# A change to a kernel

A Trainium2 kernel in raw Bass. Each change is traced through the code before it is run; then its result is given, and at the end why.

## The inputs

From the reference program:

~~~python
kernel_name = 'mk_xattn_ffn_d1_seqx_r2_1e09b0'
~~~

The reference program's inputs, by name, type and shape:

~~~text
x: float32 [32, 512, 512]
ctx_1024: float32 [32, 512, 512]
L0_xattn_igate_w: float32 [8, 1536]
L0_xattn_igate_b: float32 [8]
L0_xattn_fgate_w: float32 [8, 1536]
L0_xattn_fgate_b: float32 [8]
L0_xattn_out_w: float32 [512]
L0_ffn_attn_mask: bool [2048, 2048]
L0_ffn_Wg: float32 [512, 16]
L0_ffn_Wq: float32 [16, 512, 64]
L0_ffn_bq: float32 [16, 64]
L0_ffn_Wkv: float32 [16, 512, 128]
L0_ffn_bkv: float32 [16, 128]
L0_ffn_Wo: float32 [16, 64, 512]
L0_ffn_bo: float32 [512]
L0_ffn_ln_g: float32 [512]
L0_ffn_ln_b: float32 [512]
~~~

## The kernel

This version passes the check below. Parts that the changes do not touch are left out, as marked.

~~~python
from contextlib import ExitStack
import concourse.bass as bass
from concourse import mybir
ALU = mybir.AluOpType
ACT = mybir.ActivationFunctionType
AX = mybir.AxisListType
F32 = mybir.dt.float32
BF16 = mybir.dt.bfloat16
P = 128
MASKED = -1.0e30
LOWEST = -3.0e38
LN_EPS = 1e-5
# ... lines 13 to 35 left out
    base = 3 * G - (G + 3) // 4
# ... lines 37 to 39 left out
def after(eng, sem, value):
    if value > 0:
        eng.wait_ge(sem, value)
def recurrence_stage(nc, scope, nb, args, x1_dram, keep):
    x, ctx, consts, gate_w, gate_b, out_w, wg = args
    logits_all, rstd_all = keep
    S, E = x.shape[1:]
    NC, KC, NH = S // P, E // P, 8
    DH = E // NH
    V = DH + 1
    NE = logits_all.shape[2]
# ... lines 51 to 54 left out
    XR, CR, TR, HR, VR, NR = 20, 14, 9, 3, 3, 4
    steps = range(-AHEAD, CHUNKS + BEHIND)
    order = Rings(steps, CHUNKS)
    def sb(name, shape, dt=F32):
        return scope.enter_context(nc.sbuf_tensor("rec_" + name, shape, dt))
    def psum(name):
        return scope.enter_context(nc.psum_tensor("rec_" + name, [P, 4 * P], F32))
    def sem(name):
        return scope.enter_context(nc.semaphore("rec_" + name))
# ... lines 64 to 80 left out
    ident = sb("ident", [P, P])
    triu = sb("triu", [P, P])
    ones = sb("ones", [P, P])
# ... lines 84 to 115 left out
    rows = [sb(f"rows{p}", [P, S], BF16) for p in range(2)]
# ... lines 117 to 131 left out
    o_ps = [psum(f"o_ps{e}") for e in range(2)]
# ... lines 133 to 135 left out
    x_in = [sem(f"x_in{i}") for i in range(8)]
    c_in = [sem(f"c_in{i}") for i in range(8)]
    x1_st = [sem(f"x1_st{i}") for i in range(4)]
    const_in, setup, link_s, mean_set, means = sem("const_in"), sem("setup"), sem("setup_link"), sem("mean_set"), sem("means")
    pool_set = sem("pool_set")
# ... lines 141 to 146 left out
    part0, rest0, part1, rin_done = sem("part0"), sem("rest0"), sem("part1"), sem("rin_done")
# ... lines 148 to 150 left out
    o_full, o_read, u_full, st_done = sem("o_full"), sem("o_read"), sem("u_full"), sem("st_done")
# ... lines 152 to 166 left out
        for dst, src in ((ident[:], consts[0]), (triu[:], consts[1]), (ones[:], consts[2]), (gw_in[:], gate_w),
                         (gbias[:], gate_b), (w8[:], out_w), (wr[:], wg),
                         (kt[:].rearrange("p t k s -> p (t k s)")[:, 0:16 * P], consts[4:20].rearrange("n p f -> p n f")),
                         (qt[:].rearrange("p t k s -> p (t k s)")[:, 0:5 * P], consts[20:25].rearrange("n p f -> p n f"))):
# ... lines 171 to 286 left out
    def _(pe):
# ... lines 288 to 308 left out
        def gate_group(key):
# ... lines 310 to 327 left out
            elif kind == "g_rows":
                small(pe, sm_read, ("cumsum", n))
                for c in range(NC):
                    mm = nc.tensor.transpose(sm_ps[0:NH, c * P:(c + 1) * P], gm[:, 0, c, :], ident[:])
            elif kind == "m_columns":
# ... lines 333 to 335 left out
                mm = nc.tensor.matmul(sm_ps[:, NC * NH:2 * NC * NH], ones[0:NH, :], mend[:].rearrange("p c h -> p (c h)"),
                                      start=True, stop=True)
            elif kind == "rows":
                pe.wait_ge(rin_done, n + 1)
                o = sm_ps[0:64, 0:256].bitcast(BF16)
                for c in range(NC):
                    mm = nc.tensor.transpose(o[:, c * P:(c + 1) * P], rin[:, c].rearrange("p a b h -> p (a b h)"),
                                             ident_bf[:])
            elif kind == "router":
                pe.wait_ge(tp_read, order.transposed["x1", NC * n + NC - 1])
                for k in range(KC):
                    for c in range(NC):
                        mm = nc.tensor.matmul(sm_ps[32 * c:32 * c + 32, 0:P], wrc[:, k, :], yt[:, c, k, :],
                                              start=(k == 0), stop=(k == KC - 1))
            elif kind == "logits":
                mm = nc.tensor.transpose(sm_ps[:, 0:P], lsb[:], ident[:])
            mm.then_inc(sm_full, 1)
        def scores(g):
# ... lines 354 to 356 left out
            for k in range(KC):
                for e in range(2):
                    r = slice(DH * e, DH * (e + 1))
                    mm = nc.tensor.matmul(s_ps[e][:, k * P:(k + 1) * P], kt[r, t, k, :], qt[r, t, k, :],
                                          start=True, stop=True)
            mm.then_inc(s_full, 1)
        def log_inter(G):
# ... lines 364 to 367 left out
            for k in range(KC):
                o = l_ps[:, k * P:(k + 1) * P]
                nc.tensor.matmul(o, sel_q[:, 0, k, :], src[:, c * P:(c + 1) * P], start=(k == 0), stop=False)
                mm = nc.tensor.matmul(o, sel_q[:, 1, k, :], src[:, c * P - 1:c * P].broadcast_to([P, P]),
                                      start=False, stop=(k == KC - 1))
            mm.then_inc(l_full, 1)
        def log_decay(G, e):
# ... lines 375 to 377 left out
            cols = rows[n % 2][:, c * P:(c + 1) * P]
            nc.tensor.matmul(l_ps[:], ident_bf[:], mask_bf[:].rearrange("p k s -> p (k s)"), start=True, stop=False)
            nc.tensor.matmul(l_ps[:], cols, sel_g[:, e].rearrange("p k s -> p (k s)"), start=False, stop=False)
            for k in range(KC):
                mm = nc.tensor.matmul(l_ps[:, k * P:(k + 1) * P], sel_m[:, e, k, :], cols, start=False, stop=(k == KC - 1))
            mm.then_inc(l_full, 1)
        def products(g):
# ... lines 385 to 396 left out
            for e in range(2):
                pe.wait_ge(c_done, 2 * g + e + 1)
                for k in range(KC):
                    for s in range(0, P, DH):
                        mm = nc.tensor.matmul(o_ps[e][s:s + DH, k * V:(k + 1) * V], cmat[e][:, k, s:s + DH],
# ... lines 402 to 404 left out
        def updates(g):
            pe.wait_ge(kw_done, outer(g))
            after(pe, st_done, outer(g) - 1)
            for k in range(KC):
                for e in range(2):
                    h = 2 * k + e
                    mm = nc.tensor.matmul(u_ps[DH * e:DH * (e + 1), k * V:(k + 1) * V], kw[:, outer(g) % 2, h, :],
# ... lines 412 to 444 left out
    def _(act):
# ... lines 446 to 448 left out
        def put(dst, kind, G, scale=1.0):
# ... lines 450 to 470 left out
        def decay(g):
            after(act, st_done, outer(g - 1))
            act.wait_ge(l_read, log_at(g, "inter"))
            for k in range(KC):
                ins = nc.scalar.activation(decayed[:, k, :], state[:, k, :], ACT.Copy, scale=em[g % 2][:, k, P - 1:P])
# ... lines 476 to 519 left out
        def normalise(G):
# ... lines 521 to 523 left out
            nc.scalar.activation(xh[:, G % HR, :], xr[:, G % XR, :], ACT.Identity, bias=xrn[:, G % 4, 1:2],
                                 scale=xrn[:, G % 4, 0:1]).then_inc(x_hat, 1)
# ... lines 526 to 577 left out
    def _(dve):
        vec = nc.vector
        k = [0]
        def link(ins):
            k[0] += 1
            ins.then_inc(link_s, 1)
            dve.wait_ge(link_s, k[0])
        raw = kt[:].rearrange("p t k s -> p (t k s)")
        more = qt[:].rearrange("p t k s -> p (t k s)")
# ... lines 587 to 610 left out
        def weigh(g, e):
# ... lines 612 to 615 left out
            vec.tensor_tensor(cmat[e][:].rearrange("p k s -> p (k s)"), s_ps[e][:],
                              dmat[e][:].rearrange("p k s -> p (k s)"), ALU.mult).then_inc(c_done, 1)
        def inter_queries(G):
            dve.wait_ge(l_read, log_at(G, "inter"))
            if G >= 2:
                dve.wait_ge(o_full, G - 1)
            vec.tensor_tensor(qe[G % 2][:], qt[:, G % TR], em[G % 2][:], ALU.mult).then_inc(qe_done, 1)
        def advance(g):
# ... lines 624 to 628 left out
            else:
                dve.wait_ge(dec_done, 2 * (g // 4) + c)
                vec.tensor_tensor(state[:], decayed[:], up, ALU.add).then_inc(st_done, 1)
# ... lines 632 to 637 left out
        def variances(G):
            dve.wait_ge(sq_done, G + 1)
            after(dve, harg_done, G - 1)
            vec.tensor_reduce(ssum[:, G % 2], sq[:], AX.X, ALU.add).then_inc(ssum_done, 1)
        def head_norm(G):
            dve.wait_ge(hrs_done, G + 1)
            after(dve, x1_done, G - 1)
            vec.tensor_tensor(hn[G % 2][:], num[:, G % NR, :, 0:DH],
                              hrs[:, G % 2].unsqueeze(2).broadcast_to([P, NH, DH]), ALU.mult).then_inc(hn_done, 1)
        def input_moments(G):
            dve.wait_ge(x_in[G % 8], 16 * (G // 8 + 1))
            if G >= 4:
                dve.wait_ge(x_rs, G // 2 - 1)
            vec.bn_stats(xstat[:, G % 2, :], xr[:, G % XR, :]).then_inc(x_link, 1)
# ... lines 652 to 658 left out
        def residual(G):
            x1 = xr[:, G % XR, :]
            dve.wait_ge(hw_done, G + 1)
            vec.tensor_tensor(x1, x1, hn[G % 2][:].rearrange("p h d -> p (h d)"), ALU.add).then_inc(x1_done, 1)
        def token_moments(G):
# ... lines 664 to 666 left out
            vec.bn_stats(ystat[:, G % 2, :], xr[:, G % XR, :]).then_inc(y_link, 1)
            dve.wait_ge(y_link, G + 1)
            vec.bn_aggr(yagg[:, G % (2 * NC), :], ystat[:, G % 2, :]).then_inc(y_var, 1)
        flat = "p c h -> p (c h)"
        def gate_step(key):
# ... lines 672 to 674 left out
            if kind == "gates":
                vec.tensor_scalar(gsb[:], sm_ps[:, 0:P], gbias[:, 0:1], None, ALU.add).then_inc(sm_read, 1)
# ... lines 677 to 679 left out
            elif kind == "cumsum":
                vec.tensor_copy(cums[:].rearrange(flat), sm_ps[:, 0:NC * NH])
                after(dve, rest0, n)
                vec.tensor_tensor(gm[:, 0], gates[p][:, :, 0:NH], sm_ps[:, 0:NC * NH].rearrange("p (c h) -> p c h", c=NC),
                                  ALU.add).then_inc(sm_read, 1)
            elif kind == "g_rows":
# ... lines 686 to 688 left out
                vec.tensor_tensor(mend[:], mrow[:, P - 1::P].unsqueeze(2).broadcast_to([NH, NC, NH]),
                                  ident[0:NH, 0:NH].unsqueeze(1).broadcast_to([NH, NC, NH]), ALU.mult).then_inc(mend_done, 1)
            elif kind == "m_columns":
# ... lines 692 to 694 left out
                vec.tensor_scalar(gm[:, 1], mcol[:, 0], -1.0, None, ALU.mult).then_inc(negm_done, 1)
                vec.tensor_tensor(exarg[:, 0], gm[:, 0], mcol[:, 1], ALU.subtract)
                vec.tensor_tensor(exarg[:, 1], cums[:], mcol[:, 0], ALU.subtract).then_inc(sm_read, 1)
            elif kind == "rows":
                vec.tensor_copy(rows[p][0:64, :], sm_ps[0:64, 0:256].bitcast(BF16)).then_inc(sm_read, 1)
# ... lines 700 to 736 left out
class Shapes:
    def __init__(self, NB, S, E, NE, DH):
        self.NB, self.S, self.E, self.NE, self.DH = NB, S, E, NE, DH
# ... lines 740 to 742 left out
        self.NC = S // P
        self.T = P // self.G
        self.KC = E // P
        assert self.PK == NB and self.TOP == 2 and self.T % 8 == 0
def expert_stage(nc, scope, z, keep, x1_dram, wqkv, bqkv, wo_in, vecs, consts, tables, gather, prepared, vall, att):
# ... lines 748 to 758 stand in the diff
        return scope.enter_context(nc.psum_tensor("exp_" + name, [P, 4 * P], F32))
    def sem(name):
        return scope.enter_context(nc.semaphore("exp_" + name))
    iotab = sb("iotab", [P, NI])
    peak = sb("peak", [P, NB])
    total = sb("total", [P, NB])
    eq = sb("eq", [P, NE, NB])
    left = sb("left", [P, NE, NB])
    m1 = sb("m1", [P, NE])
    first = sb("first", [P, NE])
    second = sb("second", [P, NE])
# ... lines 770 to 777 stand in the diff
    wm = sb("w_means", [P, NE, W3])
    xg = [sb(f"x1_rows{r}", [P, 2, z.E]) for r in range(RING)]
# ... lines 780 to 789 stand in the diff
    mxb = sb("mxb", [K, P])
    tot = sb("tot", [P, K])
    rec = sb("rec", [P, K])
    t_ps = [[psum(f"t_ps{b}{i}") for i in range(2)] for b in range(2)]
    q_ps = [psum(f"q_ps{b}") for b in range(2)]
    m_ps = [psum(f"m_ps{b}") for b in range(2)]
# ... lines 796 to 808 stand in the diff
    x1_rows = x1_dram.rearrange("n s e -> (n s) e")
    @block.sync
    def _(sp):
        def weights(g):
            sp.dma_start(w[:, 4 * g:4 * g + 4], wqkv[:, 4 * g:4 * g + 4]).then_inc(w_in[g], 16)
        weights(0)
        sp.dma_start(iotab[:], consts[26, :, 0:NI]).then_inc(const_in, 16)
        sp.dma_start(ident[:], consts[0]).then_inc(const_in, 16)
        sp.dma_start(tokid[:], consts[25]).then_inc(const_in, 16)
        weights(1)
        sp.dma_start(bias[:], bqkv).then_inc(b_in, 16)
        sp.wait_ge(rows_in[1], 32)
# ... lines 821 to 832 stand in the diff
        def fetch(m):
            c, h = divmod(m, NE)
            if h == 0:
# ... lines 836 to 856 left out
    def _(pe):
        pe.wait_ge(mean_set, 1)
        def weight_means(h):
# ... lines 860 to 862 left out
            for k in range(KC):
                mm = nc.tensor.matmul(m_ps[h % 2][:, 0:W3], mean[:], w[:, h, k, :], start=(k == 0), stop=(k == KC - 1))
            mm.then_inc(mean_full, 1)
        def transposes(m):
# ... lines 867 to 869 left out
            for i in range(2):
                for k in range(KC):
                    mm = nc.tensor.transpose(t_ps[m % 2][i][:, k * P:(k + 1) * P], xg[m % RING][:, i, k * P:(k + 1) * P],
                                             ident[:])
            mm.then_inc(transposed, 1)
        def projections(m):
# ... lines 876 to 879 left out
                pe.wait_ge(q_read, m - 1)
            for i in range(2):
                for k in range(KC):
# ... lines 883 to 893 stand in the diff
        pe.wait_ge(const_in, 48)
        for m in range(UNITS + 1):
            if m < UNITS:
# ... lines 897 to 917 stand in the diff
        pe.wait_ge(max_done, 1)
        nc.tensor.transpose(m_ps[0][0:K, 0:P], mx[:], ident[:]).then_inc(max_full, 1)
        pe.wait_ge(peak_done, 1)
        nc.tensor.matmul(m_ps[1][:, 0:K], mxb[:], ident[0:K, 0:K], start=True, stop=True).then_inc(peak_full, 1)
# ... lines 922 to 925 left out
    def _(act):
# ... lines 927 to 929 left out
        def copy_means(h):
            act.wait_ge(mean_full, h + 1)
            nc.scalar.activation(wm[:, h, :], m_ps[h % 2][:, 0:W3], ACT.Copy).then_inc(mean_read, 1)
        def evict(m):
            act.wait_ge(transposed, m + 1)
            if m >= 2:
                act.wait_ge(q_full, m - 1)
# ... lines 937 to 951 stand in the diff
        for m in range(UNITS):
            c, h = divmod(m, NE)
            evict(m)
            if m + EARLY < NE:
# ... lines 956 to 965 stand in the diff
    def _(dve):
        vec = nc.vector
        n = [0]
        def link(ins):
            n[0] += 1
            ins.then_inc(link_s, 1)
            dve.wait_ge(link_s, n[0])
# ... lines 973 to 979 stand in the diff
            link(vec.tensor_tensor(eq[:], eq[:], iota, ALU.mult))
        def route(c, part):
            probs = probs_all[:, c]
            by_token = probs.rearrange("p h b -> p b h")
            rstd = rstd_all[:, c].unsqueeze(1).broadcast_to(full)
# ... lines 985 to 1011 left out
            elif part == 9:
                link(vec.tensor_reduce(second[:], eq[:], AX.X, ALU.min))
                vec.tensor_tensor(idx[:, c, :, 0], first[:], second[:], ALU.min).then_inc(idx_done, 1)
                vec.tensor_tensor(idx[:, c, :, 1], first[:], second[:], ALU.max).then_inc(idx_done, 1)
# ... lines 1016 to 1030 left out
        def read(m):
# ... lines 1032 to 1035 left out
            for i in range(2):
                rs = rsel[:, c, h, i:i + 1]
                vec.scalar_tensor_tensor(vall[:, c, h, i, :], q_ps[m % 2][:, i * W3 + 2 * DH:(i + 1) * W3], rs,
                                         bias[:, h, 2 * DH:], ALU.mult, ALU.add)
                ins = vec.scalar_tensor_tensor(qk[m % 4][:, i, :], q_ps[m % 2][:, i * W3:i * W3 + 2 * DH], rs,
                                               bias[:, h, 0:2 * DH], ALU.mult, ALU.add)
            ins.then_inc(q_read, 1)
        def logits(m):
# ... lines 1044 to 1068 stand in the diff
        centre(1)
        for part_no in range(10, 14):
            route(0, part_no)
        dve.wait_ge(b_in, 16)
        for m in range(UNITS):
            c, h = divmod(m, NE)
            if m + 2 < NE:
                centre(m + 2)
            read(m)
            if m:
# ... lines 1079 to 1087 stand in the diff
                link(vec.tensor_tensor(var[:], var[:], var[:], ALU.mult))
            if m == 47:
# ... lines 1090 to 1114 stand in the diff
        dve.wait_ge(max_full, 1)
        link(vec.tensor_reduce(mx1[:], m_ps[0][0:K, 0:P], AX.X, ALU.max))
        vec.tensor_scalar(mxb[:], ones[0:K, :], mx1[:, 0:1], None, ALU.mult).then_inc(peak_done, 1)
# ... lines 1118 to 1120 left out
        dve.wait_ge(sum_full, 1)
        link(vec.tensor_reduce(tot[:], t_ps[0][0][:, 0:NC * K].rearrange("p (c k) -> p k c", c=NC), AX.X, ALU.add))
        link(vec.reciprocal(rec[:], tot[:]))
# ... lines 1124 to 1172 stand in the diff
            r = H % XR
# ... lines 1174 to 1213 stand in the diff
            for q in range(4):
# ... lines 1215 to 1221 stand in the diff
            nc.gpsimd.tensor_tensor(rs[H % 2][:], ve[H % 2][:], mhalf[:], ALU.pow).then_inc(rs_done, 1)
# ... lines 1223 to 1322 stand in the diff
        def attend(n):
# ... lines 1324 to 1339 stand in the diff
            dve.wait_ge(zg_done, 4 * H + 4)
            for q in range(4):
# ... lines 1342 to 1358 stand in the diff
            for q in range(4):
                dve.wait_ge(stat_done, 4 * H + q + 1)
                vec.bn_aggr(agg[s][:, q, :], stat[s][:, q, :]).then_inc(agg_done, 1)
# ... lines 1362 to 1364 left out
            for q in range(4):
                vec.scalar_tensor_tensor(zt[H % ZR][:, q, :], zt[H % ZR][:, q, :], agg[s][:, q, 0:1], lg[:],
                                         ALU.subtract, ALU.mult).then_inc(zg_done, 1)
        finish(HALVES - 1)
def program(nc, x, ctx, consts, gate_w, gate_b, out_w, wg, wqkv, bqkv, wo_in, vecs, out, x1_dram):
    NB, S, E = x.shape
    NE = wqkv.shape[1]
    z = Shapes(NB, S, E, NE, wqkv.shape[3] // 3)
    with ExitStack() as kept:
        def sb(name, shape, dt=F32):
            return kept.enter_context(nc.sbuf_tensor(name, shape, dt))
        probs = sb("probs_all", [P, z.NC, NE, NB])
        keep = (probs, sb("rstd_all", [P, z.NC, NB]))
# ... lines 1378 to 1385 stand in the diff
            gather = (scope.enter_context(nc.sbuf_tensor("rowid", [P, z.NC, NE, 2], mybir.dt.uint32)),
                      scope.enter_context(nc.sbuf_tensor("rsel", [P, z.NC, NE, 2], F32)))
            expert_stage(nc, scope, z, keep, x1_dram, wqkv, bqkv, wo_in, vecs, consts, tables, gather, prepared, vall, att)
        with ExitStack() as scope:
            output_stage(nc, scope, z, x1_dram, out, prepared, tables, vall, att)
def shape_constants():
# ... lines 1392 to 1397 left out
    for e in range(2):
        for k in range(4):
            h = 2 * k + e
            for part in range(3):
                c[4 + 4 * e + k, 8 * part + h, :] = 1.0
                c[12 + 4 * e + k, 32 + 8 * part + h, :] = 1.0
    c[20] = np.where(np.arange(128)[:, None] > np.arange(128)[None, :], MASKED, 0.0)
    for k in range(4):
        for e in range(128):
# ... lines 1407 to 1414 stand in the diff
def gate_layout(igate_w, fgate_w):
    import numpy as np
    w = np.concatenate([igate_w, fgate_w], 0)
    return np.ascontiguousarray(w.reshape(16, 3, 4, 128).transpose(3, 1, 2, 0))
def gate_bias_layout(igate_b, fgate_b):
    import numpy as np
    b = np.concatenate([igate_b, fgate_b, np.zeros(16, igate_b.dtype)])
    return np.ascontiguousarray(np.tile(b, 4).reshape(128, 1))
def kernel(**inputs):
# ... lines 1424 to 1426 left out
    a = {k: np.asarray(v) for k, v in inputs.items()}
    rows = lambda v: np.ascontiguousarray(np.broadcast_to(v, (P,) + v.shape))
    wg, wq, wkv, wo = a["L0_ffn_Wg"], a["L0_ffn_Wq"], a["L0_ffn_Wkv"], a["L0_ffn_Wo"]
# ... lines 1430 to 1435 stand in the diff
        "gate_b": gate_bias_layout(a["L0_xattn_igate_b"], a["L0_xattn_fgate_b"]),
# ... lines 1437 to 1443 stand in the diff
    nc = bacc.Bacc("TRN2", target_bir_lowering=False, num_devices=1)
    aps = [nc.dram_tensor(k, v.shape, F32, kind="ExternalInput").ap() for k, v in arrays.items()]
    shape = arrays["in_x"].shape
    out = nc.dram_tensor("out", shape, F32, kind="ExternalOutput").ap()
    x1_dram = nc.dram_tensor("x1_scratch", shape, F32, kind="Internal").ap()
    program(nc, *aps, out, x1_dram)
    return run_bass_kernel_spmd(nc, [arrays], core_ids=[0]).results[0]["out"]
~~~

## The check

Each version is built for the chip and then run in the instruction-level simulator with its race detector on. The run must end, and the outputs must be finite and agree with the reference within bounds. A version can fail by a data race, a semaphore race, a deadlock, NaN or inf, wrong values, a read of memory that it has not written, or a refusal by the build. The simulator fills memory that was never written with NaN and refuses most reads of bytes that still belong to an earlier tile.

## Change 1, to the kernel above

~~~diff
--- before.py
+++ after.py
@@ -748,11 +748,11 @@
     probs_all, rstd_all = keep
     rowid, rsel = gather
     colv, sgs, epsv, tokid, ident = tables
-    wo, lg, lb, bos, cols, hot0 = prepared
+    wo, lg, lb, bo = prepared
     W3, DH, KC, NE, NC, NB = 3 * z.DH, z.DH, z.KC, z.NE, z.NC, z.NB
     UNITS, RING, EARLY = NE * NC, 6, 6
     K = 4 * NE
-    NI = NB + 1 + NC + 5
+    NI = NB + 1 + NC
     def sb(name, shape, dt=F32):
         return scope.enter_context(nc.sbuf_tensor("exp_" + name, shape, dt))
     def psum(name):
@@ -770,8 +770,6 @@
     idx = sb("idx", [P, NC, NE, 2])
     ssel = sb("sigma_sel", [P, NC, NE, 2])
     var = sb("variance", [P, NC, NB])
-    each = sb("each_four", [P, 4 * P])
-    four = sb("four", [P, P, 4])
     w = sb("wqkv", [P, NE, KC, W3])
     bias = sb("bqkv", [P, NE, W3])
     mean = sb("mean_w", [P, P])
@@ -780,10 +778,6 @@
     gt = [sb(f"rows_t{b}", [P, 2, KC, P]) for b in range(2)]
     qk = [sb(f"qk{b}", [P, 2, 2 * DH]) for b in range(4)]
     prod = [sb(f"prod{b}", [P, 4, DH]) for b in range(4)]
-    bo = sb("bo", [P, z.E])
-    rest = sb("bo_rest", [P, z.E])
-    part = sb("bo_part", [P, z.E], BF16)
-    pick = sb("pick", [P, 3])
     ones = sb("ones", [P, P])
     mx = sb("mx", [P, K])
     mx1 = sb("mx1", [K, 1])
@@ -796,13 +790,12 @@
     const_in, link_s = sem("const_in"), sem("link")
     shifted, exp_done, idx_done, rowid_done = sem("shifted"), sem("router_exp"), sem("idx_done"), sem("rowid_done")
     w_in = [sem(f"w_in{g}") for g in range(4)]
-    b_in, bo_in, out_in, mean_set = sem("b_in"), sem("bo_in"), sem("out_in"), sem("mean_set")
+    b_in, out_in, mean_set = sem("b_in"), sem("out_in"), sem("mean_set")
     rows_in = [sem(f"rows_in{r}") for r in range(RING)]
     mean_full, mean_read, centred = sem("mean_full"), sem("mean_read"), sem("centred")
     transposed, evicted = sem("transposed"), sem("evicted")
     q_full, q_read, prod_done, att_done = sem("q_full"), sem("q_read"), sem("prod_done"), sem("att_done")
-    each_done, ip_full, ip_read, sel_done = sem("each_done"), sem("ip_full"), sem("ip_read"), sem("sel_done")
-    sg_full, st_full, cols_done, dist_done = sem("sg_full"), sem("st_full"), sem("cols_done"), sem("dist_done")
+    sel_done, tables_full = sem("sel_done"), sem("tables_full")
     tables_done, max_done, max_full, peak_done = sem("tables_done"), sem("max_done"), sem("max_full"), sem("peak_done")
     peak_full, att_shifted, att_exp, sum_full = sem("peak_full"), sem("att_shifted"), sem("att_exp"), sem("sum_full")
     block = scope.enter_context(nc.Block())
@@ -821,12 +814,12 @@
         weights(2)
         weights(3)
         sp.wait_ge(transposed, NE)
-        sp.dma_start(bo[:], vecs[0]).then_inc(bo_in, 16)
+        sp.dma_start(bo[:], vecs[0, :, 0:KC]).then_inc(out_in, 16)
         sp.dma_start(lg[:], vecs[1]).then_inc(out_in, 16)
         sp.dma_start(lb[:], vecs[2]).then_inc(out_in, 16)
         sp.wait_ge(transposed, 2 * NE)
         sp.dma_start(wo[:], wo_in).then_inc(out_in, 16)
-        sp.wait_ge(out_in, 48)
+        sp.wait_ge(out_in, 64)
     @block.gpsimd
     def _(pool):
         nc.gpsimd.memset(mean[:], 1.0 / z.E).then_inc(mean_set, 1)
@@ -883,11 +876,12 @@
                     mm = nc.tensor.matmul(q_ps[m % 2][:, i * W3:(i + 1) * W3], gt[m % 2][:, i, k, :], w[:, h, k, :],
                                           start=(k == 0), stop=(k == KC - 1))
             mm.then_inc(q_full, 1)
-        def rows_of(ps, table):
-            flat = table[:].rearrange("p c h i -> p (c h i)")
-            to = ps[:].rearrange("p (c b k) -> p b c k", c=NC, b=4)
-            for b in range(4):
-                mm = nc.tensor.matmul(to[:, b], each[:, P * b:P * b + P], flat, start=(b == 0), stop=(b == 3))
+        def by_row(where, table):
+            for c in range(NC):
+                for j in range(4):
+                    mm = nc.tensor.matmul(m_ps[0][32 * j:32 * j + 32, P * where + 32 * c:P * where + 32 * c + 32],
+                                          table[:, c].rearrange("p h i -> p (h i)") if where < 2 else table[:, c],
+                                          ident[:, j::4], start=True, stop=True)
             return mm
         for h in range(EARLY):
             weight_means(h)
@@ -897,21 +891,13 @@
                 transposes(m)
             if m + EARLY < NE:
                 weight_means(m + EARLY)
-            if m == 46:
-                pe.wait_ge(each_done, 1)
+            if m == 50:
+                pe.wait_ge(sel_done, 1)
                 pe.wait_ge(idx_done, 2 * NC)
                 pe.wait_ge(mean_read, NE)
-                rows_of(m_ps[0], idx).then_inc(ip_full, 1)
-            if m == 50:
-                pe.wait_ge(sel_done, 1)
-                rows_of(m_ps[1], ssel).then_inc(sg_full, 1)
-            if m == 52:
-                pe.wait_ge(ip_read, 1)
-                for c in range(NC):
-                    for j in range(4):
-                        mm = nc.tensor.matmul(m_ps[0][32 * j:32 * j + 32, 32 * c:32 * c + 32], var[:, c, :],
-                                              ident[:, j::4], start=(c == 0), stop=(c == NC - 1))
-                mm.then_inc(st_full, 1)
+                by_row(0, idx)
+                by_row(1, ssel)
+                by_row(2, var).then_inc(tables_full, 1)
             if m > 0:
                 projections(m - 1)
         pe.wait_ge(tables_done, 1)
@@ -937,15 +923,6 @@
             for i in range(2):
                 nc.scalar.activation(gt[m % 2][:, i].rearrange("p k s -> p (k s)"), t_ps[m % 2][i][:], ACT.Copy
                                      ).then_inc(evicted, 1)
-        def distance(hp):
-            act.wait_ge(cols_done, 2)
-            act.wait_ge(ip_read, 1)
-            nc.scalar.activation(hot0[:, hp, :], cols[:], ACT.Abs, bias=colv[:, hp:hp + 1], scale=-1.0
-                                 ).then_inc(dist_done, 1)
-        def mark(m):
-            act.wait_ge(dist_done, 2 * NC)
-            h = hot0[:, 4 * m:4 * m + 4, :]
-            nc.scalar.activation(h, h, ACT.Relu, bias=1.0, scale=-1.0)
         router_exp(0)
         for h in range(EARLY):
             copy_means(h)
@@ -956,10 +933,6 @@
                 copy_means(m + EARLY)
             if h == 2 and c + 1 < NC:
                 router_exp(c + 1)
-            if 53 <= m < 61:
-                distance(m - 53)
-            if m in (61, 62):
-                mark(m - 61)
         act.wait_ge(att_shifted, 1)
         nc.scalar.activation(att[:], att[:], ACT.Exp, scale=DH ** -0.5).then_inc(att_exp, 1)
     @block.vector
@@ -973,7 +946,6 @@
         full = [P, NE, NB]
         iota = iotab[:, 0:NB].unsqueeze(1).broadcast_to(full)
         base = iotab[:, NB:NB + 1]
-        ours = iotab[:, NB + 1 + NC:NB + 5 + NC]
         def matches(src, value):
             link(vec.tensor_tensor(eq[:], src, value[:].unsqueeze(2).broadcast_to(full), ALU.is_equal))
         def numbered():
@@ -1044,25 +1016,6 @@
             c, h = divmod(m, NE)
             dve.wait_ge(prod_done, m + 1)
             vec.tensor_reduce(att[:, c, 4 * h:4 * h + 4], prod[m % 4][:], AX.X, ALU.add).then_inc(att_done, 1)
-        def split_bias(part_no):
-            if part_no == 0:
-                dve.wait_ge(bo_in, 16)
-                for k in range(3):
-                    link(vec.tensor_copy(pick[:, k:k + 1], ident[:, k:k + 1]))
-            elif part_no == 1:
-                link(vec.tensor_copy(part[:], bo[:]))
-                link(vec.tensor_tensor(rest[:], bo[:], part[:], ALU.subtract))
-            elif part_no == 2:
-                link(vec.tensor_scalar(bos[:], part[:], pick[:, 0:1], None, ALU.mult))
-                link(vec.tensor_copy(part[:], rest[:]))
-            elif part_no == 3:
-                link(vec.tensor_tensor(rest[:], rest[:], part[:], ALU.subtract))
-                link(vec.scalar_tensor_tensor(bos[:], part[:], pick[:, 1:2], bos[:], ALU.mult, ALU.add))
-            else:
-                link(vec.scalar_tensor_tensor(bos[:], rest[:], pick[:, 2:3], bos[:], ALU.mult, ALU.add))
-        def own(ps):
-            link(vec.tensor_tensor(four[:], ps[:].rearrange("p (k q) -> p k q", q=4),
-                                   ours.unsqueeze(1).broadcast_to([P, P, 4]), ALU.mult))
         for part_no in range(10):
             route(0, part_no)
         centre(0)
@@ -1079,9 +1032,6 @@
                 logits(m - 1)
             if c + 1 < NC:
                 route(c + 1, h)
-            if m == 15:
-                vec.tensor_copy(each[:].rearrange("p (b q) -> p b q", q=4), ident[:].unsqueeze(2).broadcast_to([P, P, 4])
-                                ).then_inc(each_done, 1)
             if m == 31:
                 link(vec.reciprocal(var[:], rstd_all[:]))
             if m == 46:
@@ -1090,25 +1040,12 @@
                 vec.reciprocal(ssel[:].rearrange("p c h i -> p (c h i)"), rsel[:].rearrange("p c h i -> p (c h i)")
                                ).then_inc(sel_done, 1)
             if m == 48:
-                vec.tensor_copy(cols[:, 0:P], tokid[:]).then_inc(cols_done, 1)
-                vec.tensor_scalar(cols[:, P:2 * P], tokid[:], float(P), None, ALU.add).then_inc(cols_done, 1)
                 vec.memset(ones[:], 1.0)
-            if m == 49:
-                dve.wait_ge(ip_full, 1)
-                own(m_ps[0])
-            if m == 50:
-                link(vec.tensor_reduce(colv[:], four[:], AX.X, ALU.add))
-                vec.tensor_scalar(colv[:], colv[:], base, None, ALU.add).then_inc(ip_read, 1)
-            if m == 51:
-                dve.wait_ge(sg_full, 1)
-                own(m_ps[1])
             if m == 52:
-                vec.tensor_reduce(sgs[:], four[:], AX.X, ALU.add)
-            if m == 53:
-                dve.wait_ge(st_full, 1)
-                vec.tensor_scalar(epsv[:], m_ps[0][:, 0:P], LN_EPS, None, ALU.mult).then_inc(tables_done, 1)
-            if 54 <= m < 59:
-                split_bias(m - 54)
+                dve.wait_ge(tables_full, 1)
+                vec.tensor_scalar(colv[:], m_ps[0][:, 0:P], base, None, ALU.add)
+                vec.tensor_copy(sgs[:], m_ps[0][:, P:2 * P])
+                vec.tensor_scalar(epsv[:], m_ps[0][:, 2 * P:3 * P], LN_EPS, None, ALU.mult).then_inc(tables_done, 1)
         logits(UNITS - 1)
         dve.wait_ge(att_done, UNITS)
         vec.tensor_reduce(mx[:], att[:].rearrange("p c k -> p k c"), AX.X, ALU.max).then_inc(max_done, 1)
@@ -1124,49 +1061,49 @@
         link(vec.tensor_tensor(att[:], att[:], rec[:].unsqueeze(1).broadcast_to([P, NC, K]), ALU.mult))
 def output_stage(nc, scope, z, x1_dram, out, prepared, scatter_tables, vall, att):
     colv, sgs, epsv, tokid, ident = scatter_tables
-    wo, lg, lb, bos, cols, hot0 = prepared
-    DH, E, NE, NC, NB = z.DH, z.E, z.NE, z.NC, z.NB
+    wo, lg, lb, bo = prepared
+    DH, E, NE, NC, NB, KC = z.DH, z.E, z.NE, z.NC, z.NB, z.KC
     HP = NE // 2
     NBLK = z.S // 32
-    HALVES = 2 * NBLK
-    XR, ZR = 4, 3
+    TILES = z.S // 4
+    HALVES = TILES // 4
+    XR, ZR, LEAD = 4, 3, 10
     def sb(name, shape, dt=F32):
         return scope.enter_context(nc.sbuf_tensor("out_" + name, shape, dt))
     def psum(name):
         return scope.enter_context(nc.psum_tensor("out_" + name, [P, 4 * P], F32))
     def sem(name):
         return scope.enter_context(nc.semaphore("out_" + name))
-    ones = sb("ones", [P, P], BF16)
     mhalf = sb("mhalf", [P, 4])
-    t1 = sb("part1", [P, NE // 2, DH])
-    av = [[sb(f"av{p}{i}", [P, NE, DH]) for i in range(2)] for p in range(2)]
-    avz = [sb(f"av_t{b}", [P, HP, 32, 2, 2]) for b in range(2)]
-    ao = [sb(f"ao{b}", [P, HP, E]) for b in range(2)]
-    dist = sb("distance", [P, 4, 2 * P])
-    hot = [hot0, sb("hot1", [P, HP, 2 * P])]
+    t1 = sb("part1", [P, HP, DH])
+    av = [sb(f"av{p}", [P, HP, DH]) for p in range(2)]
+    avt = [sb(f"av_t{p}", [P, HP, 2, P]) for p in range(2)]
+    aot = [sb(f"ao_t{p}", [P, KC, 32, 2 * NE]) for p in range(2)]
+    ao = [sb(f"ao{p}", [P, E]) for p in range(4)]
+    dist = sb("distance", [P, P])
+    hot = [sb(f"hot{p}", [P, P]) for p in range(4)]
     xt = [sb(f"x1_half{r}", [P, 4, E]) for r in range(XR)]
     zt = [sb(f"z_half{r}", [P, 4, E]) for r in range(ZR)]
     stat = [sb(f"stat{r}", [P, 4, 6]) for r in range(2)]
     agg = [sb(f"agg{r}", [P, 4, 2]) for r in range(2)]
     ve = [sb(f"ve{r}", [P, 4]) for r in range(2)]
     rs = [sb(f"rs{r}", [P, 4]) for r in range(2)]
-    t_ps = [psum(f"t_ps{i}") for i in range(2)]
-    o_ps = [psum(f"o_ps{i}") for i in range(2)]
-    z_ps = [psum(f"z_ps{r}") for r in range(4)]
+    t_ps = psum("t_ps")
+    p_ps = [psum(f"p_ps{i}") for i in range(2)]
+    r_ps = [psum(f"r_ps{i}") for i in range(2)]
+    z_ps = [psum(f"z_ps{r}") for r in range(3)]
     pool_set = sem("pool_set")
     t0_done, t1_done, av_done = sem("t0_done"), sem("t1_done"), sem("av_done")
     at_full, at_read = sem("at_full"), sem("at_read")
-    o_full, o_read = sem("o_full"), sem("o_read")
+    p_full, p_read, r_full, r_read = sem("p_full"), sem("p_read"), sem("r_full"), sem("r_read")
     dist_done, hot_done, z_full, z_read = sem("dist_done"), sem("hot_done"), sem("z_full"), sem("z_read")
     stat_done, agg_done, ve_done, rs_done = sem("stat_done"), sem("agg_done"), sem("ve_done"), sem("rs_done")
     zg_done, xb_done, out_done = sem("zg_done"), sem("xb_done"), sem("out_done")
     x_in = [sem(f"x_in{r}") for r in range(XR)]
     o_st = [sem(f"o_st{r}") for r in range(XR)]
     block = scope.enter_context(nc.Block())
-    x_view = x1_dram.rearrange("n (b r m j) e -> b m j n r e", r=4, m=2, j=4)
-    o_view = out.rearrange("n (b r m j) e -> b m j n r e", r=4, m=2, j=4)
-    def half_tiles(t, H):
-        return t[:, H // 2 * 8:H // 2 * 8 + 8].rearrange("p (r m) -> p m r", m=2)[:, H % 2]
+    x_view = x1_dram.rearrange("n (b t j) e -> b j n t e", t=4, j=4)
+    o_view = out.rearrange("n (b t j) e -> b j n t e", t=4, j=4)
     @block.sync
     def _(sp):
         def load(H):
@@ -1174,40 +1111,36 @@
             if H >= XR:
                 sp.wait_ge(o_st[r], 64 * (H // XR))
             for j in range(4):
-                sp.dma_start(xt[r][j * NB:(j + 1) * NB], x_view[H // 2, H % 2, j]).then_inc(x_in[r], 16)
+                sp.dma_start(xt[r][j * NB:(j + 1) * NB], x_view[H, j]).then_inc(x_in[r], 16)
         for H in range(3):
             load(H)
         for H in range(HALVES):
             sp.wait_ge(out_done, 4 * (H + 1))
             for j in range(4):
-                sp.dma_start(o_view[H // 2, H % 2, j], xt[H % XR][j * NB:(j + 1) * NB]).then_inc(o_st[H % XR], 16)
+                sp.dma_start(o_view[H, j], xt[H % XR][j * NB:(j + 1) * NB]).then_inc(o_st[H % XR], 16)
             if H + 3 < HALVES:
                 load(H + 3)
         for r in range(XR):
             sp.wait_ge(o_st[r], 64 * (HALVES // XR))
     @block.gpsimd
     def _(pool):
-        for b in range(2):
-            nc.gpsimd.memset(avz[b][:], 0.0)
-        nc.gpsimd.memset(ones[:], 1.0)
         nc.gpsimd.memset(mhalf[:], -0.5).then_inc(pool_set, 1)
         pool.wait_ge(pool_set, 1)
         def attend(c, n):
             i, q = divmod(n, 2)
+            k = 4 * c + n
             hs = slice(8 * q, 8 * q + 8)
             p = att[:, c, :].rearrange("p (h i j) -> p h i j", i=2, j=2)[:, hs, i]
-            dst = av[c % 2][i][:, hs, :]
-            full = [P, NE // 2, DH]
-            if n == 0:
-                after(pool, at_full, 4 * (c - 1))
-            pool.wait_ge(av_done, 4 * c + n)
-            nc.gpsimd.tensor_tensor(dst, vall[:, c, hs, 0, :], p[:, :, 0].unsqueeze(2).broadcast_to(full), ALU.mult
+            full = [P, HP, DH]
+            pool.wait_ge(av_done, k)
+            pool.wait_ge(at_full, k - 1)
+            nc.gpsimd.tensor_tensor(av[n % 2][:], vall[:, c, hs, 0, :], p[:, :, 0].unsqueeze(2).broadcast_to(full), ALU.mult
                                     ).then_inc(t0_done, 1)
             nc.gpsimd.tensor_tensor(t1[:], vall[:, c, hs, 1, :], p[:, :, 1].unsqueeze(2).broadcast_to(full), ALU.mult
                                     ).then_inc(t1_done, 1)
-            pool.wait_ge(t0_done, 4 * c + n + 1)
-            pool.wait_ge(t1_done, 4 * c + n + 1)
-            nc.gpsimd.tensor_tensor(dst, dst, t1[:], ALU.add).then_inc(av_done, 1)
+            pool.wait_ge(t0_done, k + 1)
+            pool.wait_ge(t1_done, k + 1)
+            nc.gpsimd.tensor_tensor(av[n % 2][:], av[n % 2][:], t1[:], ALU.add).then_inc(av_done, 1)
         for n in range(2):
             attend(1, n)
         for H in range(HALVES):
@@ -1215,7 +1148,7 @@
                 pool.wait_ge(z_read, 4 * H + q + 1)
                 nc.gpsimd.tensor_tensor(xt[H % XR][:, q, :], xt[H % XR][:, q, :], lb[:], ALU.add).then_inc(xb_done, 1)
             pool.wait_ge(agg_done, 4 * H + 4)
-            nc.gpsimd.tensor_tensor(ve[H % 2][:], agg[H % 2][:, :, 1], half_tiles(epsv, H), ALU.add).then_inc(ve_done, 1)
+            nc.gpsimd.tensor_tensor(ve[H % 2][:], agg[H % 2][:, :, 1], epsv[:, 4 * H:4 * H + 4], ALU.add).then_inc(ve_done, 1)
             pool.wait_ge(ve_done, H + 1)
             if H >= 2:
                 pool.wait_ge(out_done, 4 * (H - 1))
@@ -1223,100 +1156,97 @@
             c, n = divmod(H + 2, 8)
             if n < 4 and c + 1 < NC:
                 attend(c + 1, n)
+    def projected(u):
+        return z_ps if u in (1, 3) else p_ps
     @block.scalar
     def _(act):
         act.wait_ge(pool_set, 1)
-        def spread(B):
-            act.wait_ge(at_full, B + 1)
+        def put_sums(k):
+            c, n = divmod(k, 4)
+            i, q = divmod(n, 2)
+            act.wait_ge(at_full, k + 1)
+            if c >= 2:
+                act.wait_ge(p_full, 4 * 4 * (c - 1))
+            nc.scalar.activation(avt[c % 2][:, 4 * q:4 * q + 4, i, :], t_ps[:].rearrange("p (h b) -> p h b", h=4), ACT.Copy
+                                 ).then_inc(at_read, 1)
+        def put_projection(u):
+            B, k = divmod(u, 4)
+            act.wait_ge(p_full, u + 1)
             if B >= 2:
-                act.wait_ge(o_full, 8 * (B - 1))
+                act.wait_ge(r_full, 8 * (B - 1))
             for e in range(2):
-                r = slice(DH * e, DH * (e + 1))
-                ins = nc.scalar.activation(avz[B % 2][r, :, :, e, :],
-                                           t_ps[B % 2][r].rearrange("p (h i b) -> p h b i", h=HP, i=2), ACT.Copy)
-            ins.then_inc(at_read, 1)
-        def evict(B, hp):
-            k = 8 * B + hp
-            act.wait_ge(o_full, k + 1)
-            if B >= 2:
-                act.wait_ge(z_full, 2 * (B - 1))
-            nc.scalar.activation(ao[B % 2][:, hp, :], o_ps[k % 2][:], ACT.Copy, scale=sgs[:, k:k + 1]).then_inc(o_read, 1)
-        def distance(B, hp):
-            k = 8 * B + hp
-            if k >= 12:
-                act.wait_ge(hot_done, 2 * (B - 1) + hp // 4)
-            nc.scalar.activation(dist[:, hp % 4, :], cols[:], ACT.Abs, bias=colv[:, k:k + 1], scale=-1.0
-                                 ).then_inc(dist_done, 1)
-        def mark(B, m):
-            act.wait_ge(dist_done, 8 * (B - 1) + 4 * m + 4)
-            if B >= 2:
-                act.wait_ge(z_full, 2 * (B - 1))
-            nc.scalar.activation(hot[B % 2][:, 4 * m:4 * m + 4, :], dist[:], ACT.Relu, bias=1.0, scale=-1.0
-                                 ).then_inc(hot_done, 1)
-        spread(0)
-        for hp in range(HP):
-            evict(0, hp)
-        spread(1)
-        for H in range(HALVES):
-            B, m = divmod(H, 2)
-            if B + 1 < NBLK:
-                for hp in range(4 * m, 4 * m + 4):
-                    distance(B + 1, hp)
-                mark(B + 1, m)
-                for hp in range(4 * m, 4 * m + 4):
-                    evict(B + 1, hp)
-            if m == 0 and B + 2 < NBLK:
-                spread(B + 2)
+                nc.scalar.activation(aot[B % 2][:, k].rearrange("p b (h e i) -> p b h e i", e=2, i=2)[:, :, :, e, :],
+                                     projected(u)[e][:].rearrange("p (h i b) -> p b h i", i=2, b=32), ACT.Identity,
+                                     bias=bo[:, k:k + 1]).then_inc(p_read, 1)
+        def put_rows(T):
+            act.wait_ge(r_full, T + 1)
+            if T >= 4:
+                act.wait_ge(z_full, T - 3)
+            nc.scalar.activation(ao[T % 4][:], r_ps[T % 2][:], ACT.Copy, scale=sgs[:, T:T + 1]).then_inc(r_read, 1)
+        def mark(T):
+            if T >= 1:
+                act.wait_ge(hot_done, T)
+            nc.scalar.activation(dist[:], tokid[:], ACT.Abs, bias=colv[:, T:T + 1], scale=-1.0).then_inc(dist_done, 1)
+            act.wait_ge(dist_done, T + 1)
+            if T >= 4:
+                act.wait_ge(z_full, T - 3)
+            nc.scalar.activation(hot[T % 4][:], dist[:], ACT.Relu, bias=1.0, scale=-1.0).then_inc(hot_done, 1)
+        for n in range(4):
+            put_sums(n)
+        for T in range(-LEAD, TILES):
+            if T % 2 == 0 and T + LEAD < 8 * NBLK:
+                put_projection((T + LEAD) // 2)
+            if 0 <= T + 2 < TILES:
+                put_rows(T + 2)
+            if T >= 0 and T % 32 in (4, 8, 12, 16) and T // 32 + 1 < NC:
+                put_sums(4 * (T // 32 + 1) + T % 32 // 4 - 1)
+            if 0 <= T + 4 < TILES:
+                mark(T + 4)
     @block.tensor
     def _(pe):
-        pe.wait_ge(pool_set, 1)
-        def av_transposes(B):
-            c, rows = B // 4, slice(32 * (B % 4), 32 * (B % 4) + 32)
-            after(pe, at_read, B - 1)
-            for n in range(4):
-                i, q = divmod(n, 2)
-                pe.wait_ge(av_done, 4 * c + n + 1)
-                for hp in range(4 * q, 4 * q + 4):
-                    o = (2 * hp + i) * 32
-                    mm = nc.tensor.transpose(t_ps[B % 2][:, o:o + 32],
-                                             av[c % 2][i][rows, 2 * hp:2 * hp + 2, :].rearrange("p h d -> p (h d)"),
-                                             ident[rows, rows])
+        def sums_by_head(k):
+            pe.wait_ge(av_done, k + 1)
+            after(pe, at_read, k)
+            for m in range(4):
+                mm = nc.tensor.transpose(t_ps[:, m * P:(m + 1) * P],
+                                         av[k % 2][:, 2 * m:2 * m + 2, :].rearrange("p h d -> p (h d)"), ident[:])
             mm.then_inc(at_full, 1)
-        def project(B, hp):
-            k = 8 * B + hp
-            if hp == 0:
-                pe.wait_ge(at_read, B + 1)
-            if k >= 2:
-                pe.wait_ge(o_read, k - 1)
-            o = o_ps[k % 2]
-            nc.tensor.matmul(o[:], ones[:], bos[:], start=True, stop=False)
-            nc.tensor.matmul(o[:], avz[B % 2][:, hp].rearrange("p b e i -> p (b e i)"), wo[:, hp, :],
-                             start=False, stop=True).then_inc(o_full, 1)
-        def scatter(H):
-            B, m = divmod(H, 2)
-            pe.wait_ge(o_read, 8 * (B + 1))
-            if B:
-                pe.wait_ge(hot_done, 2 * B)
-            if H:
-                pe.wait_ge(z_read, 4 * H)
+        def project(u):
+            B, k = divmod(u, 4)
+            c, b = divmod(B, 4)
+            if u % 16 == 0:
+                pe.wait_ge(at_read, 4 * (c + 1))
+            after(pe, p_read, 2 * (u - 1) if u < 4 else 2 * u)
             for hp in range(HP):
-                for r in range(4):
-                    g = slice(32 * r, 32 * r + 32)
-                    mm = nc.tensor.matmul(z_ps[r][:], hot[B % 2][g, hp, m * P:(m + 1) * P], ao[B % 2][g, hp, :],
-                                          start=(hp == 0), stop=(hp == HP - 1))
-            mm.then_inc(z_full, 1)
-        av_transposes(0)
-        av_transposes(1)
-        for hp in range(HP):
-            project(0, hp)
-        for H in range(HALVES):
-            B, m = divmod(H, 2)
-            if m == 0 and B + 2 < NBLK:
-                av_transposes(B + 2)
-            scatter(H)
-            if B + 1 < NBLK:
-                for hp in range(4 * m, 4 * m + 4):
-                    project(B + 1, hp)
+                for e in range(2):
+                    r = slice(DH * e, DH * (e + 1))
+                    mm = nc.tensor.matmul(projected(u)[e][:, 64 * hp:64 * hp + 64], wo[r, hp, P * k:P * k + P],
+                                          avt[c % 2][r, hp, :, 32 * b:32 * b + 32], start=True, stop=True)
+            mm.then_inc(p_full, 1)
+        def rows(T):
+            B, t = divmod(T, 8)
+            pe.wait_ge(p_read, 8 * (B + 1))
+            after(pe, r_read, T - 1)
+            for k in range(KC):
+                mm = nc.tensor.transpose(r_ps[T % 2][:, P * k:P * k + P],
+                                         aot[B % 2][:, k, 4 * t:4 * t + 4, :].rearrange("p b h -> p (b h)"), ident[:])
+            mm.then_inc(r_full, 1)
+        def scatter(T):
+            pe.wait_ge(r_read, T + 1)
+            pe.wait_ge(hot_done, T + 1)
+            after(pe, z_read, T - 2)
+            nc.tensor.matmul(z_ps[T % 3][:], hot[T % 4][:], ao[T % 4][:], start=True, stop=True).then_inc(z_full, 1)
+        for n in range(4):
+            sums_by_head(n)
+        for T in range(-LEAD, TILES):
+            if T >= 0:
+                scatter(T)
+            if T % 2 == 0 and T + LEAD < 8 * NBLK:
+                project((T + LEAD) // 2)
+            if 0 <= T + 2 < TILES:
+                rows(T + 2)
+            if T >= 0 and T % 32 in (4, 8, 12, 16) and T // 32 + 1 < NC:
+                sums_by_head(4 * (T // 32 + 1) + T % 32 // 4 - 1)
     @block.vector
     def _(dve):
         vec = nc.vector
@@ -1324,16 +1254,16 @@
             i, q = divmod(n, 2)
             hs = slice(8 * q, 8 * q + 8)
             p = att[:, 0, :].rearrange("p (h i j) -> p h i j", i=2, j=2)[:, hs, i]
-            dst = av[0][i][:, hs, :]
-            full = [P, NE // 2, DH]
+            full = [P, HP, DH]
             after(dve, av_done, n)
-            vec.tensor_tensor(dst, vall[:, 0, hs, 0, :], p[:, :, 0].unsqueeze(2).broadcast_to(full), ALU.mult
+            after(dve, at_full, n - 1)
+            vec.tensor_tensor(av[n % 2][:], vall[:, 0, hs, 0, :], p[:, :, 0].unsqueeze(2).broadcast_to(full), ALU.mult
                               ).then_inc(t0_done, 1)
             vec.tensor_tensor(t1[:], vall[:, 0, hs, 1, :], p[:, :, 1].unsqueeze(2).broadcast_to(full), ALU.mult
                               ).then_inc(t1_done, 1)
             dve.wait_ge(t0_done, n + 1)
             dve.wait_ge(t1_done, n + 1)
-            vec.tensor_tensor(dst, dst, t1[:], ALU.add).then_inc(av_done, 1)
+            vec.tensor_tensor(av[n % 2][:], av[n % 2][:], t1[:], ALU.add).then_inc(av_done, 1)
         def finish(H):
             dve.wait_ge(rs_done, H + 1)
             dve.wait_ge(xb_done, 4 * H + 4)
@@ -1342,17 +1272,17 @@
                 x1 = xt[H % XR][:, q, :]
                 vec.scalar_tensor_tensor(x1, zt[H % ZR][:, q, :], rs[H % 2][:, q:q + 1], x1, ALU.mult, ALU.add
                                          ).then_inc(out_done, 1)
-        for n_piece in range(4):
-            attend(n_piece)
+        for n in range(4):
+            attend(n)
         for H in range(HALVES):
-            B, m = divmod(H, 2)
             s = H % 2
-            dve.wait_ge(z_full, H + 1)
             dve.wait_ge(x_in[H % XR], 64 * (H // XR + 1))
             if H >= ZR:
                 dve.wait_ge(out_done, 4 * (H - ZR + 1))
             for q in range(4):
-                vec.tensor_tensor(zt[H % ZR][:, q, :], z_ps[q][:], xt[H % XR][:, q, :], ALU.add).then_inc(z_read, 1)
+                T = 4 * H + q
+                dve.wait_ge(z_full, T + 1)
+                vec.tensor_tensor(zt[H % ZR][:, q, :], z_ps[T % 3][:], xt[H % XR][:, q, :], ALU.add).then_inc(z_read, 1)
             for q in range(4):
                 dve.wait_ge(z_read, 4 * H + q + 1)
                 vec.bn_stats(stat[s][:, q, :], zt[H % ZR][:, q, :]).then_inc(stat_done, 1)
@@ -1378,8 +1308,7 @@
         with ExitStack() as scope:
             recurrence_stage(nc, scope, NB, (x, ctx, consts, gate_w, gate_b, out_w, wg), x1_dram, keep)
         tables = tuple(sb(name, [P, P]) for name in ("colv", "sigma_rows", "eps_var", "tokid", "ident2"))
-        prepared = (sb("wo", [P, NE // 2, E]), sb("ln_g", [P, E]), sb("ln_b", [P, E]), sb("bo_split", [P, E], BF16),
-                    sb("cols", [P, 2 * P]), sb("hot_first", [P, NE // 2, 2 * P]))
+        prepared = (sb("wo", [P, NE // 2, E]), sb("ln_g", [P, E]), sb("ln_b", [P, E]), sb("bo_t", [P, z.KC]))
         vall = sb("v_all", [P, z.NC, NE, 2, z.DH])
         att = sb("att", [P, z.NC, NE * 4])
         with ExitStack() as scope:
@@ -1407,8 +1336,7 @@
             c[24, e, 8 * k + 2 * k + e // 64] = 1.0 / 64
     c[25] = np.arange(128)
     c[26, :, 0:32] = np.arange(32) - 64.0
-    c[26, :, 32] = np.arange(128) // 4 % 8 * 32 + 64.0
-    c[26, :, 37:41] = np.arange(128)[:, None] % 4 == np.arange(4)
+    c[26, :, 32] = np.arange(128) // 32 * 32 + 64.0
     for k in range(4):
         c[26, :, 33 + k] = np.arange(128) + 128 * k + 64 * 512
     return c
@@ -1430,6 +1358,8 @@
     E, NE = wg.shape
     DH = wq.shape[2]
     wqkv = np.concatenate([wq, wkv], 2).reshape(NE, E // P, P, 3 * DH).transpose(2, 0, 1, 3)
+    bo = np.zeros((P, E), np.float32)
+    bo[:, 0:E // P] = a["L0_ffn_bo"].reshape(E // P, P).T
     arrays = {
         "x": a["x"], "ctx": a["ctx_1024"], "consts": shape_constants(),
         "gate_w": gate_layout(a["L0_xattn_igate_w"], a["L0_xattn_fgate_w"]),
@@ -1437,7 +1367,7 @@
         "out_w": rows(a["L0_xattn_out_w"]), "wg": wg.reshape(E // P, P, NE).transpose(1, 0, 2),
         "wqkv": wqkv, "bqkv": rows(np.concatenate([a["L0_ffn_bq"], a["L0_ffn_bkv"]], 1)),
         "wo": wo.reshape(NE // 2, 2 * DH, E).transpose(1, 0, 2),
-        "vecs": np.stack([rows(a["L0_ffn_bo"]), rows(a["L0_ffn_ln_g"]), rows(a["L0_ffn_ln_b"])]),
+        "vecs": np.stack([bo, rows(a["L0_ffn_ln_g"]), rows(a["L0_ffn_ln_b"])]),
     }
     arrays = {k: np.ascontiguousarray(v) for k, v in arrays.items()}
     arrays = {"in_" + k: v for k, v in arrays.items()}
~~~

### Trace

1. The diff in order.
   - Expert stage: `prepared` becomes `wo, lg, lb, bo`. `NI` drops to 37. `each`, `four`, the bias-split buffers and their semaphores go, and `tables_full` is new.
   - Sync: `bo` is loaded from `vecs[0, :, 0:KC]`, and the final wait becomes 64.
   - PE: `by_row` writes three column ranges of `m_ps[0]` at m == 50.
   - ACT: `distance` and `mark` leave the expert stage.
   - DVE: three table evictions at m == 52.
   - Output stage: new `av`, `avt`, `aot`, `ao`, `hot`, `dist`; PSUM `t_ps`, `p_ps`, `r_ps`, `z_ps`; new DRAM views; new loops on ACT and PE.
   - Host: constant 26 and the `bo` layout.

2. Sizes follow from the constants: E = 512, KC = 4, NE = 16, NB = 32, DH = 64, S = 512, NC = 4. So HP = 8, NBLK = 16, TILES = 128, HALVES = 32, UNITS = 64.

3. Are the `by_row` inputs ready? PE at m = 50 waits for `sel_done`, which DVE gives at m = 47. `read(47)` needs `projections(47)`, which PE issues at m = 48, so there is no cycle. `idx_done` 8 comes from `route(3, 9)` at m = 41. `var` is finished through `link` soon after m = 31, ahead of `sel_done` on the same queue. `mean_read` = NE frees both `m_ps` banks.

4. Does `start=True` on every piece destroy neighbours? The Trainium skill's PSUM page says that `first_mm` clears bits and not data. Each piece is one complete product in its own 32 columns, so nothing later accumulates. Columns 0..383 on all four quadrants are written, and DVE reads exactly those after `tables_full`. PE reuses `m_ps[0]` only after `tables_done` and `max_done`, behind all three reads in DVE's FIFO.

5. What lands where? Output [32j+m, 32c+n] = table[token 4n+j, c, m]. With T = 32c+n, column T holds tokens 4T+j, row 32j + 2h + i. The new `base` is `p // 32 * 32 + 64`, cancelling the iota's -64, so `colv` = 32j + batch. `epsv` has row 32j + b. `NI` = 37 still covers constants 33 to 36.

6. `bo`: the host array has [p, k] = bo[128k+p], matching a per-partition bias for output chunk k. Four DMAs increment `out_in`, and the 64 matches. The destination is kept memory with no other writer.

7. Attention sums. Is `av[n % 2]` overwritten early? Piece k waits for `at_full` ≥ k-1, the completion of `sums_by_head(k-2)`. `t1` reuse waits for `av_done` k. Pool's first piece, k = 4, waits for `av_done` 4, so DVE's `t0_done` and `t1_done` waits cannot be met by Pool's increments.

8. `t_ps` is single: PE waits `at_read` ≥ k. `put_sums` writes `avt[c % 2]`; for c = 2 it waits `p_full` 16, the last unit of chunk 0. Partitions are (e d) for head pair 4q+m, the row layout of `wo`.

9. Projections. For each e, K = 64 rows go to bank e, so the two row tiles never share a bank. Eight head pairs × 64 fill 512 columns. The rhs is [64, 2, 32] against a two-dimensional output of 64 columns; is that refused? The removed, passing `rows_of` wrote a 3-D `to[:, b]` from a 2-D `flat`, so differing ranks with equal counts build.

10. PSUM reuse by unit: u = 0 is in `p_ps`, 1 in `z_ps`, 2 in `p_ps` after `p_read` 2, 3 in `z_ps` after 4, 4 in `p_ps` after 8, 5 after 10, the read of unit 4. Can `scatter(0)` hit `z_ps` while ACT still reads unit 3? `project(4)` at T = -2 has already made PE wait for `p_read` 8. Closed.

11. `aot`: index 4hp+2e+i = 2·head+i, agreeing with step 5. `put_projection` for B = 2 waits `r_full` 8, so tiles 0..7 were transposed. `rows(T)` waits `p_read` 8(B+1), which is four units times two. The transpose of four tokens by 32 gives row 32j+2h+i, columns of E. Bias is added before the `sgs` scale, as in the old product.

12. Rings: `r_ps[T % 2]` waits `r_read` T-1. `ao[T % 4]` and `hot[T % 4]` wait `z_full` T-3. `z_ps[T % 3]` waits `z_read` T-2. `dist` waits `hot_done` T, then its own `dist_done` T+1. Each count is exactly the prior user. At T = 127, `scatter(127)` waits `z_read` 125, the read of tile 124, from the same bank 1.

13. Deadlock? At T = -10 PE issues unit 0 after `at_read` 4, which ACT's four initial `put_sums` supply. At T = 6, `put_projection(8)` needs `r_full` 8, given by `rows(7)` at T = 5. At T = 22 unit 16 needs `at_read` 8; `put_sums(7)` ran at T = 16. ACT's `mark(T+4)` needs `scatter(T)`, whose `ao` and `hot` were made in iterations T-2 and T-4.

14. Pool could block PE. `attend(1, 2)` in H = 0 needs `at_full` 5, from PE T = 4; `scatter(4)` needs only `z_read` 2, and `sums_by_head(4)` uses `av_done` 5 from Pool's prologue. `attend(2, 2)` in H = 8 needs `at_full` 9 at T = 36, where `scatter(36)` needs `z_read` 34, reachable in DVE's H = 8. `sums_by_head(10)` at T = 44 then has its input. In Pool's H loop `rs_done` precedes each attend, so `finish` is not held. The last group repeats this 32 tiles later.

15. Views: token 16H+4t+j = 4(4H+t)+j, matching partitions 32j+n, `z_ps` rows and `epsv[:, 4H:4H+4]`. DVE now waits `z_full` T+1 per tile. The dropped memsets served buffers that no longer exist; `mhalf` keeps its wait.

16. Space: kept buffers are about 64 KiB and the output stage about 121 KiB, near 185 KiB of the 208 usable. Banks: 1+2+2+3 = 8. No new output uses GpSimd on PSUM; all new PSUM writes are fp32.

17. Weighing: no step ended in a fault. The riskiest new access is units 1 and 3 borrowing `z_ps`, closed by `after(pe, p_read, 2 * (u - 1) if u < 4 else 2 * u)`. The left-out lines of `finish` and the DVE loop are unchanged. The forecast is a pass.

Verdict before the run: it passes the check (chance of passing: 88 in 100).

### Result

The version passed the check. It also gave the right result on a Trainium2 chip.

## Why change 1 passed

A near version failed with a data race:

~~~text
PsumBankConflict: PSUM bank conflict (core 0): PE WRITE(out_p_ps0) and the earlier PE WRITE(out_p_ps0) both use PSUM bank 1, partitions 0-31, and nothing orders them: the earlier instruction is PE instruction #12520 and engine PE is only synchronized with PE instructions through #12519. PSUM collision: two Tensor Engine matmuls from different row tiles (stationary operands at SBUF partitions 0 and 64, tiling mode 64x128) write the same PSUM bank quadrant (partitions 0-127 and 0-127) without ordering. The PE array runs different row tiles of one tiling mode concurrently; on trn2 this is NRT error 1004 (PSUM_COLLISION) at 4 or more fp32 columns per matmul and silently wrong sums at 1-2 columns [cut]
~~~

From that version to this one (the hunks that bear on the fault; 2 others are left out):

~~~diff
--- before.py
+++ after.py
@@ -1157,4 +1157,6 @@
             if n < 4 and c + 1 < NC:
                 attend(c + 1, n)
+    def projected(u):
+        return z_ps if u in (1, 3) else p_ps
     @block.scalar
     def _(act):
@@ -1165,16 +1167,16 @@
             act.wait_ge(at_full, k + 1)
             if c >= 2:
-                act.wait_ge(p_full, 8 * 4 * (c - 1))
+                act.wait_ge(p_full, 4 * 4 * (c - 1))
             nc.scalar.activation(avt[c % 2][:, 4 * q:4 * q + 4, i, :], t_ps[:].rearrange("p (h b) -> p h b", h=4), ACT.Copy
                                  ).then_inc(at_read, 1)
         def put_projection(u):
-            B, piece = divmod(u, 8)
-            k, g = divmod(piece, 2)
+            B, k = divmod(u, 4)
             act.wait_ge(p_full, u + 1)
             if B >= 2:
                 act.wait_ge(r_full, 8 * (B - 1))
-            nc.scalar.activation(aot[B % 2][:, k, :, NE * g:NE * g + NE],
-                                 p_ps[u % 2][:].rearrange("p (h b) -> p b h", b=32), ACT.Identity, bias=bo[:, k:k + 1]
-                                 ).then_inc(p_read, 1)
+            for e in range(2):
+                nc.scalar.activation(aot[B % 2][:, k].rearrange("p b (h e i) -> p b h e i", e=2, i=2)[:, :, :, e, :],
+                                     projected(u)[e][:].rearrange("p (h i b) -> p b h i", i=2, b=32), ACT.Identity,
+                                     bias=bo[:, k:k + 1]).then_inc(p_read, 1)
         def put_rows(T):
             act.wait_ge(r_full, T + 1)
@@ -1211,17 +1213,14 @@
             mm.then_inc(at_full, 1)
         def project(u):
-            B, piece = divmod(u, 8)
-            k, g = divmod(piece, 2)
+            B, k = divmod(u, 4)
             c, b = divmod(B, 4)
-            if u % 32 == 0:
+            if u % 16 == 0:
                 pe.wait_ge(at_read, 4 * (c + 1))
-            after(pe, p_read, u - 1)
-            for hp in range(4 * g, 4 * g + 4):
+            after(pe, p_read, 2 * (u - 1) if u < 4 else 2 * u)
+            for hp in range(HP):
                 for e in range(2):
                     r = slice(DH * e, DH * (e + 1))
-                    o = ((hp - 4 * g) * 2 + e) * 64
-                    mm = nc.tensor.matmul(p_ps[u % 2][:, o:o + 64], wo[r, hp, P * k:P * k + P],
-                                          avt[c % 2][r, hp, :, 32 * b:32 * b + 32],
-                                          start=True, stop=True)
+                    mm = nc.tensor.matmul(projected(u)[e][:, 64 * hp:64 * hp + 64], wo[r, hp, P * k:P * k + P],
+                                          avt[c % 2][r, hp, :, 32 * b:32 * b + 32], start=True, stop=True)
             mm.then_inc(p_full, 1)
         def rows(T):
~~~

The place that could most easily break is `project(u)`. Its K = 64 products use the stationary slice `wo[r, hp, ...]` at SBUF partitions 0 or 64, so `e` selects a row tile. The message and the Trainium skill's PSUM page state the same rule: different row tiles of one tiling mode must not write one bank quadrant without ordering, and PE queue order alone does not give it.

The near version wrote both `e` into `p_ps[u % 2][:, o:o + 64]`. Disjoint columns do not help. Its message names `out_p_ps0`, stationary operands at partitions 0 and 64, and mode 64x128. It says that the earlier write is PE instruction #12520, while PE is synchronized only through #12519. Here the output is `projected(u)[e][:, 64 * hp:64 * hp + 64]`, so within a unit bank `e` receives only row tile `e`.

Across units, `after(pe, p_read, 2 * (u - 1) if u < 4 else 2 * u)` orders reuse. Units 2 and 3 wait for 2 and 4, the reads of units 0 and 1 in the same pair. Unit 4 waits for 8. That wait precedes `scatter(0)` on PE, so the borrowed `z_ps` banks have been read before the scatters use them.

The trace in hindsight. The forecast was right. Step 9 decided it: "the two row tiles never share a bank" is what the near version violated. Step 10 closes the reuse of the banks across units; the last step ranks that borrowing as the riskiest access, although the near failure lay in step 9's place.

Step 3 is false at "`var` is finished through `link` soon after m = 31". Only the reciprocal runs there; the squaring `link(vec.tensor_tensor(var[:], var[:], var[:], ALU.mult))` stands under `if m == 46`. That still precedes `sel_done` at m = 47 on DVE, so the conclusion holds.

Step 9's acceptance of differing operand ranks was inferred from removed code; the successful build settles it.

To carry over. When small-K matmuls are packed into PSUM, list for each bank quadrant the start partition of every stationary operand written into it. Two different row tiles of one tiling mode that would write one bank quadrant need separate banks or quadrants, or a completion wait or an explicit drain between them, even at disjoint columns.
